# A change to a kernel

A Trainium2 kernel in raw Bass. Each change is traced through the code before it is run; then its result is given, and at the end why.

## The inputs

The reference program's inputs, by name, type and shape:

~~~text
x: float32 [16, 64, 512]
ctx_4096: float32 [16, 64, 512]
pos_BxS2: int32 [16, 64]
mask_BxSxS2_ik0: int32 [16, 64, 64]
L0_xattn_Wq: float32 [512, 4096]
L0_xattn_bq: float32 [4096]
L0_xattn_Wkv: float32 [512, 2048]
L0_xattn_bkv: float32 [2048]
L0_xattn_Wo: float32 [4096, 512]
L0_xattn_bo: float32 [512]
L0_ffn_W_base: float32 [512, 512]
L0_ffn_b_base: float32 [512]
L0_ffn_W_gate: float32 [8, 512]
L0_ffn_W_thr: float32 [1, 512]
L0_ffn_b_thr: float32 [1]
L0_ffn_A: float32 [8, 16, 512]
L0_ffn_B: float32 [8, 512, 16]
L1_xattn_Wq: float32 [512, 4096]
L1_xattn_Wk: float32 [512, 1024]
L1_xattn_Wv: float32 [512, 1024]
L1_xattn_Wo: float32 [4096, 512]
L1_ffn_W_res: float32 [16, 512]
L1_ffn_W_pre: float32 [4, 512]
L1_ffn_W_post: float32 [4, 512]
L1_ffn_H_res_base: float32 [4, 4]
L1_ffn_H_pre_base: float32 [4]
L1_ffn_H_post_base: float32 [4]
L1_ffn_gate: float32 [1]
L1_ffn_W_branch: float32 [128, 128]
~~~

## The kernel

This version passes the check below. Parts that the changes do not touch are left out, as marked.

~~~python
from contextlib import ExitStack
import numpy as np
import concourse.bass as bass
from concourse import mybir
ALU = mybir.AluOpType
ACT = mybir.ActivationFunctionType
AX = mybir.AxisListType
F32 = mybir.dt.float32
F32R = mybir.dt.float32r
I32 = mybir.dt.int32
U8 = mybir.dt.uint8
P = 128
B, S = 16, 64
D = 512
NT = B * S
TILES = NT // P
HALF = NT // 2
HT = TILES // 2
HB = B // 2
KC = D // P
GROUPS, GH, DH = 8, 4, 128
PAIRS = HB // 2
EXPERTS, RANK = 8, 16
STREAMS, CH = 4, 128
MAX_POS = 512
SCALE = 1.0 / float(np.sqrt(np.float32(DH)))
MASKED = float(np.float32(-1e9) * np.sqrt(np.float32(DH)))
LN_EPS = 1e-5
RMS_EPS = 1.1920929e-07
TAU = 0.1
CYCLES, INNER = 5, 9
RING = 6
FFN0_SET = GROUPS
L1_SET = GROUPS + 1
def bass_two_layers(nc, x_in_ap, ctx_t, pos, mask, wq0, bqkv0, wkv0, wo0, bo0, wbase_t, bbase, gates_t,
                    b_thr, a_t, b_mat, wq1, wk1, wv1, wo1, mix_t, mix_base, gate, w_branch, tables, out):
    with ExitStack() as ctx:
        def sb(name, shape, dt=F32):
            return ctx.enter_context(nc.sbuf_tensor(name, shape, dt))
        def sem(name):
            return ctx.enter_context(nc.semaphore(name))
# ... lines 42 to 46 left out
        wq_raw, wq_hi, wq_lo = sb("wq_raw", [P, KC, D]), sb("wq_hi", [P, KC, D], F32R), sb("wq_lo", [P, KC, D], F32R)
        wk_raw, wk_hi, wk_lo = sb("wk_raw", [P, KC, DH]), sb("wk_hi", [P, KC, DH], F32R), sb("wk_lo", [P, KC, DH], F32R)
        wv_raw, wv_hi, wv_lo = sb("wv_raw", [P, KC, DH]), sb("wv_hi", [P, KC, DH], F32R), sb("wv_lo", [P, KC, DH], F32R)
        wo_raw, wo_hi, wo_lo = sb("wo_raw", [P, GH, D]), sb("wo_hi", [P, GH, D], F32R), sb("wo_lo", [P, GH, D], F32R)
# ... lines 51 to 54 left out
        probs = sb("probs", [P, 2, HB, S])
        probs_t = sb("probs_t", [P, PAIRS, 2, GH * S])
# ... lines 57 to 61 left out
        cos = sb("cos", [P, NT])
        sin = sb("sin", [P, NT])
        rot = sb("rot", [P, 4, HALF])
        masked_out = sb("masked_out", [P, B, S], U8)
        masked_value = sb("masked_value", [P, 1])
        ident = sb("ident", [P, P])
# ... lines 68 to 76 left out
        logits = sb("logits", [P, TILES, 24])
# ... lines 78 to 81 left out
        ring = ctx.enter_context(nc.psum_tensor("ring", [P, RING, 512], F32))
        scores = ctx.enter_context(nc.psum_tensor("scores", [P, 2, 512], F32))
# ... lines 84 to 105 left out
        mix_ready, mix_out, mix_cols, mix_order = [sem(n) for n in ("mix_ready", "mix_out", "mix_cols", "mix_order")]
        pp_exp_in, pp_exp_out, pp_ready, gate_scalar = [
            sem(n) for n in ("pp_exp_in", "pp_exp_out", "pp_ready", "gate_scalar")]
        sink_order, sink_to_act, sink_from_act = sem("sink_order"), sem("sink_to_act"), sem("sink_from_act")
        pre_terms, pre_sum, pre_t_ready, pre_t_out, y_ready, y_out, y_terms, y_added = [
            sem(n) for n in ("pre_terms", "pre_sum", "pre_t_ready", "pre_t_out", "y_ready", "y_out", "y_terms", "y_added")]
        mixed, out_done = sem("mixed"), sem("out_done")
        att = [{n: sem(f"{n}{layer}") for n in (
            "scores_ready",
            "masked",
# ... lines 116 to 137 left out
        def layer_of(a):
            return 1 if a is att[1] else 0
        def bank(s, j):
            return ring[:, (15 * (s % 2) + j) % RING, :]
        def tok(t):
            return slice(t * P, (t + 1) * P)
        def half(h):
            return slice(h * HALF, (h + 1) * HALF)
        def qk_done(a):
            return a["qk_out"] if layer_of(a) else a["qk_read"]
        def probs_t_of(heads, second):
            rows = slice(S * second, S * second + S)
            return probs_t[rows, :, second, heads * P:(heads + 1) * P]
        q_by_seq = q[:].rearrange("p a n -> p (a n)").rearrange("p (b h s) -> p b h s", b=HB, h=GH)
        def by_seq(ap):
            return ap.rearrange("p (b s) -> p b s", s=S)
        def o_view(o, b):
            return o[:, :, tok(b)].rearrange("p h (b q) -> p b h q", b=2)
        z_nat_of = [q, rot, q, rot, q, wo_raw, wq_raw, wo_raw]
        Z, T, K = (rot[:, 2, i * P:(i + 1) * P].rearrange("p (t i j) -> p t i j", i=STREAMS, j=STREAMS) for i in range(3))
        lse = rot[:, 3, 0:2 * TILES * STREAMS].rearrange("p (a t n) -> p a t n", a=2, n=STREAMS)
        fac = rot[:, 3, 64:64 + 2 * TILES * STREAMS].rearrange("p (a t n) -> p a t n", a=2, n=STREAMS)
        red = rot[:, 3, 128:128 + 2 * TILES * STREAMS].rearrange("p (a t n) -> p a t n", a=2, n=STREAMS)
        def halves(ap, h):
            return ap[:, h * HT:(h + 1) * HT]
        def over_rows(ap):
            return ap.unsqueeze(2).broadcast_to([P, HT, STREAMS, STREAMS])
        def over_cols(ap):
            return ap.unsqueeze(3).broadcast_to([P, HT, STREAMS, STREAMS])
        def turned(ap):
            return ap.rearrange("p t i j -> p t j i")
        block = ctx.enter_context(nc.Block())
        @block.sync
        def _(sp):
# ... lines 172 to 178 left out
            def load_qkv(layer, g, split_sets):
                for raw, src, width, arrived, split in (
                        (wq_raw, wq_of[layer], D, wq_in, wq_lo_done),
                        (wk_raw, wk_of[layer], DH, wk_in, wk_lo_done),
                        (wv_raw, wv_of[layer], DH, wv_in, wv_lo_done)):
                    if split_sets is not None:
                        sp.wait_ge(split, split_sets)
                    sp.dma_start(raw[:], src[:, :, bass.ds(g * width, width)]).then_inc(arrived, 16)
            def load_qk_bias(g):
                sp.dma_start(qk_bias[:], bqkv0[:, bass.ds(g * (GH + 2), GH + 1)]).then_inc(qk_bias_in, 16)
            def load_v_bias(g):
                sp.dma_start(v_bias[:], bqkv0[:, bass.ds(g * (GH + 2) + GH, 2)]).then_inc(v_bias_in, 16)
            def load_wo(layer, g):
                sp.dma_start(wo_raw[:], wo_of[layer][:, bass.ds(g, 1), :, :].rearrange("p a h n -> p (a h) n")).then_inc(wo_in, 16)
# ... lines 193 to 209 left out
            sp.wait_ge(wq_lo_done, GROUPS)
            sp.dma_start(wq_raw[:], wbase_t.rearrange("(c p) n -> p c n", p=P)).then_inc(wq_in, 16)
            sp.wait_ge(wk_lo_done, GROUPS)
            sp.dma_start(wk_raw[:], a_t.rearrange("(c p) n -> p c n", p=P)).then_inc(wk_in, 16)
            sp.wait_ge(pads_made, 1)
            sp.dma_start(wv_raw[:, :, 0:EXPERTS + 1], gates_t.rearrange("(c p) n -> p c n", p=P)).then_inc(wv_in, 16)
            sp.wait_ge(wo_lo_done, GROUPS)
            sp.dma_start(wo_raw[:, 0, :], b_mat).then_inc(wo_in, 16)
            sp.wait_ge(bias_added, TILES)
            sp.dma_start(bias_row[:], bbase.partition_broadcast(P)).then_inc(row_in, 16)
            load_qkv(1, 0, L1_SET)
# ... lines 221 to 227 left out
            sp.dma_start(wk_raw[:, 0, :], w_branch).then_inc(wk_in, 16)
            sp.wait_ge(pads_made, 2)
            sp.dma_start(wv_raw[:, :, 0:24], mix_t.rearrange("(c p) n -> p c n", p=P)).then_inc(wv_in, 16)
            for t in range(TILES):
                sp.wait_ge(mixed, 16 * (t + 1))
                sp.dma_start(out_of[:, t, :], x[:, t, :]).then_inc(out_done, 16)
            sp.wait_ge(out_done, 16 * TILES)
        @block.tensor
        def _(pe):
            def split_product(dst, hi_a, lo_a, hi_b, lo_b, stop=True):
                n = len(hi_a)
                for c in range(n):
                    pe.matmul(dst, hi_a[c], hi_b[c], start=(c == 0), stop=False)
                    pe.matmul(dst, hi_a[c], lo_b[c], start=False, stop=False)
                    last = pe.matmul(dst, lo_a[c], hi_b[c], start=False, stop=stop and c == n - 1)
                return last
            def chunks(w, cols=slice(0, DH)):
                return [w[:, c, cols] for c in range(w.shape[1])]
            def norm_turn(m):
                for t in range(HT):
# ... lines 248 to 251 left out
                    for c in range(KC):
                        last = pe.transpose(dst[:, tok(c)], z_nat_of[m][:, t, tok(c)], ident[:])
                    last.then_inc(zt_ready, 1)
            def project_qk(a, s, h, dst_of, new_set=None, previous=None):
                if new_set is not None:
                    pe.wait_ge(wq_hi_done, new_set + 1)
# ... lines 258 to 271 left out
            def project_out(a, s, dst_of):
                for i in range(HT):
                    split_product(dst_of(7 + i), chunks(o_hi, tok(i)), chunks(o_lo, tok(i)),
                                  chunks(wo_hi, slice(0, D)), chunks(wo_lo, slice(0, D))).then_inc(a["op_ready"], 1)
# ... lines 276 to 362 left out
            for h in range(2):
# ... lines 364 to 393 left out
                for t in range(HT):
                    pe.matmul(base_bank[t], rot[:, 0, tok(t)], wo_raw[:, 0, :], start=False, stop=True)\
                        .then_inc(ffn_sum, 1)
            pe.wait_ge(ffn_added, TILES)
            attention(1)
            for h in range(2):
# ... lines 400 to 409 left out
                    mm = pe.transpose(ring[:, 4 + h, tok(t)], (k, v_t)[h][:, tok(t)], ident[:])
                mm.then_inc(mix_cols, 1)
            for h in range(2):
                pe.wait_ge(pre_sum, 2 * h + 2)
                for t in range(HT):
                    mm = pe.transpose(ring[:, 2 + h, tok(t)], rot[:, h, tok(t)], ident[:])
                mm.then_inc(pre_t_ready, 1)
                pe.wait_ge(pre_t_out, h + 1)
                pe.wait_ge(wk_in, 16 * (L1_SET + GROUPS + 1))
                for t in range(HT):
                    mm = pe.matmul(ring[:, h, tok(t)], cos[:, tok(HT * h + t)], wk_raw[:, 0, :], start=True, stop=True)
                mm.then_inc(y_ready, 1)
        @block.scalar
        def _(act):
            def norm_root(m):
                act.wait_ge(var_ready, m + 1)
                act.activation(rstd[:], rstd[:], ACT.Sqrt).then_inc(std_ready, 1)
            def norm_hi(m):
                for t in range(HT):
                    act.wait_ge(zt_ready, HT * m + t + 1)
                    act.activation(z_hi[:, :, tok(HT * (m % 2) + t)],
                                   scores[:, t % 2, :].rearrange("p (c n) -> p c n", c=KC), ACT.Copy)\
                        .then_inc(z_hi_ready, 1)
            def split_hi(raw, hi, arrived, loads, done):
                act.wait_ge(arrived, loads * 16)
                act.activation(hi[:], raw[:], ACT.Copy).then_inc(done, 1)
            def copy_qk(a, g, idx, parity):
                act.wait_ge(qk_bias_in, g * 16 + 16)
                for i in range(5):
# ... lines 439 to 443 left out
                    else:
                        act.activation(k[:], src, ACT.Identity, bias=qk_bias[:, GH:GH + 1]).then_inc(a["qk_read"], 1)
            def step(a, g, h, last=False):
                s = g * 2 + h
# ... lines 448 to 531 left out
            for h in range(2):
# ... lines 533 to 537 left out
                act.wait_ge(gate_exp_in, h + 1)
                act.activation(gate_w[:], gate_w[:], ACT.Exp).then_inc(gate_exp_out, 1)
            act.wait_ge(ffn_sum, 1 + HT)
            attention(1)
# ... lines 542 to 554 left out
            for h in range(2):
                act.wait_ge(mix_ready, h + 1)
                act.activation((k, v_t)[h][:], ring[:, 2 + h, :], ACT.Copy).then_inc(mix_out, 1)
            act.wait_ge(pp_exp_in, 1)
            lp = logits[:, :, 16:24]
            act.activation(lp, lp, ACT.Exp).then_inc(pp_exp_out, 1)
            act.activation(scalars[:, 1:2], scalars[:, 1:2], ACT.Exp, scale=-1.0).then_inc(gate_scalar, 1)
            act.wait_ge(pp_ready, 1)
            def sinkhorn_act():
                with act.Fori(0, CYCLES) as c:
                    for stage in range(2):
                        for h in range(2):
                            act.wait_ge(sink_to_act, c * 12 + stage * 4 + h + 1)
                            act.activation(halves(K, h), halves(T, h), ACT.Exp).then_inc(sink_from_act, 1)
                        for h in range(2):
                            act.wait_ge(sink_to_act, c * 12 + stage * 4 + 2 + h + 1)
                            r = halves(red[:, 1], h)
                            act.activation(r, r, ACT.Ln).then_inc(sink_from_act, 1)
                    for h in range(2):
                        act.wait_ge(sink_to_act, c * 12 + 8 + h + 1)
                        act.activation(halves(K, h), halves(T, h), ACT.Exp).then_inc(sink_from_act, 1)
                    for h in range(2):
                        act.wait_ge(sink_to_act, c * 12 + 10 + h + 1)
                        for a in range(2):
                            f = halves(fac[:, a], h)
                            act.activation(f, f, ACT.Ln).then_inc(sink_from_act, 1)
            def branch_terms(h):
                for t in range(HT):
                    tile = HT * h + t
                    for n in range(STREAMS):
                        last = act.activation(q[:, t, tok(n)], (wq_raw, wo_raw)[h][:, t, tok(n)], ACT.Copy,
                                              scale=logits[:, tile, 16 + n:17 + n])
                last.then_inc(pre_terms, 1)
            def branch_out(h):
                for t in range(HT):
                    tile = HT * h + t
                    for n in range(STREAMS):
                        last = act.activation(o_terms[:, t, tok(n)], sin[:, tok(tile)], ACT.Copy,
                                              scale=logits[:, tile, 20 + n:21 + n])
                last.then_inc(y_terms, 1)
            o_terms = probs_t[:].rearrange("p a b n -> p a (b n)")
            for h in range(2):
                if h:
                    act.wait_ge(pre_sum, 2)
                branch_terms(h)
            for h in range(2):
                act.wait_ge(pre_t_ready, h + 1)
                act.activation(cos[:, half(h)], ring[:, 2 + h, :], ACT.Copy).then_inc(pre_t_out, 1)
                act.wait_ge(y_ready, h + 1)
                act.activation(sin[:, half(h)], ring[:, h, :], ACT.Copy).then_inc(y_out, 1)
                act.wait_ge(y_out, h + 1)
                if h:
                    act.wait_ge(y_added, 1)
                branch_out(h)
            sinkhorn_act()
            for h in range(2):
                act.wait_ge(sink_to_act, CYCLES * 12 + h + 1)
                act.activation(halves(K, h), halves(T, h), ACT.Exp).then_inc(sink_from_act, 1)
        @block.gpsimd
        def _(pool):
            def split_lo(raw, hi, lo, hi_done, sets, done):
                pool.wait_ge(hi_done, sets)
                pool.tensor_tensor(lo[:], raw[:], hi[:], ALU.subtract).then_inc(done, 1)
            def add_bias(m):
                for t in range(HT):
                    tile = HT * (m % 2) + t
                    pool.wait_ge(z_nat_ready, HT * m + t + 1)
                    pool.tensor_tensor(x[:, tile, :], x[:, tile, :], bias_row[:], ALU.add).then_inc(bias_added, 1)
            def turn_add(a, idx, parity):
                for i in range(5):
                    b = (parity + i) % 2
                    pool.wait_ge(a["qk_read"], idx + i + 1)
                    pool.tensor_tensor(q_by_seq[:, :, i, :] if i < GH else by_seq(k[:]),
                                       by_seq(rot[:, b, :]), by_seq(rot[:, 2 + b, :]), ALU.add)\
                        .then_inc(a["qk_out"], 1)
            def step(a, g, h, last=False):
                s = g * 2 + h
                n = g + L1_SET * layer_of(a)
                n_wo = g + GROUPS * layer_of(a)
                for hp in range(2):
                    pool.wait_ge(a["row_inv"], s * 2 + hp + 1)
                    pool.tensor_tensor(probs[:, hp], probs[:, hp],
                                       row_inv_sb[:, hp, :].unsqueeze(2).broadcast_to([P, HB, S]), ALU.mult)\
# ... lines 638 to 668 left out
            split_lo(wv_raw, wv_hi, wv_lo, wv_hi_done, 1, wv_lo_done)
            pool.wait_ge(ctx_lo_done, 1)
            pool.memset(probs_t[:], 0.0).then_inc(zeros_made, 1)
            pool.wait_ge(row_in, 16)
            add_bias(0)
            add_bias(1)
            attention(0)
            pool.wait_ge(wv_lo_done, GROUPS)
            pool.memset(wv_raw[:], 0.0).then_inc(pads_made, 1)
            split_lo(wq_raw, wq_hi, wq_lo, wq_hi_done, FFN0_SET + 1, wq_lo_done)
            split_lo(wk_raw, wk_hi, wk_lo, wk_hi_done, FFN0_SET + 1, wk_lo_done)
            split_lo(wv_raw, wv_hi, wv_lo, wv_hi_done, FFN0_SET + 1, wv_lo_done)
            pool.wait_ge(row_in, 32)
            add_bias(2)
            add_bias(3)
# ... lines 684 to 686 left out
            attention(1)
            pool.wait_ge(wv_lo_done, L1_SET + GROUPS)
            pool.memset(wv_raw[:], 0.0).then_inc(pads_made, 1)
            split_lo(wv_raw, wv_hi, wv_lo, wv_hi_done, L1_SET + GROUPS + 1, wv_lo_done)
            for h in range(2):
                pool.wait_ge(pre_terms, h + 1)
                pool.tensor_tensor(q[:, :, 0:2 * P], q[:, :, 0:2 * P], q[:, :, 2 * P:], ALU.add).then_inc(pre_sum, 1)
                pool.wait_ge(pre_sum, 2 * h + 1)
                pool.tensor_tensor(rot[:, h, :].rearrange("p (t n) -> p t n", n=P), q[:, :, 0:P], q[:, :, P:2 * P], ALU.add)\
                    .then_inc(pre_sum, 1)
            for h in range(2):
                pool.wait_ge(y_terms, h + 1)
                pool.tensor_tensor(x[:, h * HT:(h + 1) * HT, :], x[:, h * HT:(h + 1) * HT, :],
                                   probs_t[:].rearrange("p a b n -> p a (b n)"), ALU.add).then_inc(y_added, 1)
        @block.vector
        def _(dve):
            def norm_nat(m):
                base = (2 * HT + 1) * m
                h = m % 2
                if m:
                    dve.wait_ge(norm_order, base)
                    dve.wait_ge(z_nat_ready, HT * m)
                if m == 6:
                    dve.wait_ge(wq_lo_done, L1_SET + GROUPS)
                if m == 7:
                    dve.wait_ge(wo_lo_done, 2 * GROUPS)
                for t in range(HT):
                    if m < 2:
                        dve.wait_ge(x_in[h], 16)
                    elif m in (2, 3):
                        dve.wait_ge(att[0]["o_added"], 8 * GROUPS - 2 * HT + HT * (h + 1))
                    elif m in (4, 5):
                        dve.wait_ge(ffn_added, HT * (h + 1))
                    else:
                        dve.wait_ge(att[1]["o_added"], 8 * GROUPS - 2 * HT + HT * (h + 1))
                    dve.bn_stats(stats[:, t, :], x[:, HT * h + t, :]).then_inc(norm_order, 1)
                for t in range(HT):
                    dve.wait_ge(norm_order, base + t + 1)
                    dve.bn_aggr(mean_var[:, t, :], stats[:, t, :]).then_inc(norm_order, 1)
                dve.wait_ge(norm_order, base + 2 * HT)
                dve.tensor_scalar(rstd[:], mean_var[:, :, 1], LN_EPS, None, ALU.add).then_inc(var_ready, 1)
                dve.wait_ge(std_ready, m + 1)
                dve.reciprocal(rstd[:], rstd[:]).then_inc(norm_order, 1)
                dve.wait_ge(norm_order, base + 2 * HT + 1)
                for t in range(HT):
                    ins = dve.tensor_scalar(z_nat_of[m][:, t, :], x[:, HT * h + t, :], mean_var[:, t, 0:1], rstd[:, t:t + 1],
                                            ALU.subtract, ALU.mult)
                    ins.then_inc(z_nat_ready, 1)
            def norm_lo(m):
                for t in range(HT):
                    dve.wait_ge(z_hi_ready, HT * m + t + 1)
                    cols = tok(HT * (m % 2) + t)
                    dve.tensor_tensor(z_lo[:, :, cols], scores[:, t % 2, :].rearrange("p (c n) -> p c n", c=KC),
                                      z_hi[:, :, cols], ALU.subtract).then_inc(z_split, 1)
# ... lines 741 to 751 left out
            def add_out(a, s, h_prev):
                for i in range(HT):
                    tile = HT * h_prev + i
                    dve.wait_ge(a["op_ready"], s * 4 - 4 + i + 1)
                    dve.tensor_tensor(x[:, tile, :], bank(1 - h_prev, 7 + i), x[:, tile, :], ALU.add).then_inc(a["o_added"], 1)
# ... lines 757 to 826 left out
            def one_hot(c):
                if c >= 2:
                    dve.wait_ge(onehot_used, c - 1)
                dve.tensor_scalar(rot[:, 2 * (c % 2):2 * (c % 2) + 2, :].rearrange("p a n -> p (a n)"), sin[:], pos_col[:, c:c + 1],
                                  None, ALU.is_equal).then_inc(onehot_ready, 1)
            def split_ctx_lo(h):
                raw = wo_raw[:] if h else probs_t[:].rearrange("p a b n -> p a (b n)")
                dve.wait_ge(ctx_hi_done, h + 1)
                dve.tensor_tensor(ctx_lo[:, :, half(h)], raw, ctx_hi[:, :, half(h)], ALU.subtract).then_inc(ctx_lo_done, 1)
# ... lines 836 to 853 left out
                def over_experts(ap):
                    return ap.broadcast_to([P, HT, EXPERTS])
# ... lines 856 to 890 left out
            for h in range(2):
# ... lines 892 to 898 left out
                for t in range(HT):
                    tile = HT * h + t
                    dve.wait_ge(ffn_sum, tile + 1)
                    dve.wait_ge(bias_added, TILES + tile + 1)
                    dve.tensor_tensor(x[:, tile, :], ring[:, (4, 5, 0, 1)[t], :], x[:, tile, :], ALU.add).then_inc(ffn_added, 1)
            attention(1)
            norm_lo(7)
            dve.wait_ge(sq_done, TILES)
            dve.tensor_scalar(rms[:], rms[:], 1.0 / D, RMS_EPS, ALU.mult, ALU.add).then_inc(ms_ready, 1)
            dve.wait_ge(rms_root, 1)
            dve.reciprocal(rms[:], rms[:]).then_inc(mix_order, 1)
            dve.wait_ge(mix_order, 1)
            for h in range(2):
                dve.wait_ge(mix_cols, h + 1)
                dve.tensor_tensor(halves(logits, h), ring[:, 4 + h, :].rearrange("p (t n) -> p t n", n=P)[:, :, 0:24],
                                  halves(rms, h).unsqueeze(2).broadcast_to([P, HT, 24]), ALU.mult).then_inc(mix_order, 1)
            dve.wait_ge(mix_order, 3)
            dve.tensor_tensor(logits[:], logits[:], mix_base_sb[:].unsqueeze(1).broadcast_to([P, TILES, 24]), ALU.add)\
                .then_inc(mix_order, 1)
            dve.wait_ge(mix_order, 4)
            lp = logits[:, :, 16:24].rearrange("p t (a n) -> p t a n", n=STREAMS)
            pp4 = pp[:].unsqueeze(3).broadcast_to([P, TILES, 2, STREAMS])
            dve.tensor_scalar(Z.rearrange("p t i j -> p t (i j)"), logits[:, :, 0:16], 1.0 / TAU, None, ALU.mult).then_inc(mix_order, 1)
            dve.memset(lse[:], 0.0).then_inc(sink_order, 1)
            dve.tensor_reduce(pp[:], lp, AX.X, ALU.max).then_inc(mix_order, 1)
            dve.wait_ge(mix_order, 6)
            dve.tensor_tensor(lp, lp, pp4, ALU.subtract).then_inc(pp_exp_in, 1)
            dve.wait_ge(pp_exp_out, 1)
            dve.tensor_reduce(pp[:], lp, AX.X, ALU.add).then_inc(mix_order, 1)
            dve.wait_ge(mix_order, 7)
            dve.reciprocal(pp[:], pp[:]).then_inc(mix_order, 1)
            dve.wait_ge(mix_order, 8)
            dve.tensor_tensor(lp, lp, pp4, ALU.mult).then_inc(pp_ready, 1)
            dve.wait_ge(gate_scalar, 1)
            dve.tensor_scalar(scalars[:, 1:2], scalars[:, 1:2], 1.0, None, ALU.add).then_inc(mix_order, 1)
            dve.wait_ge(mix_order, 9)
            dve.reciprocal(scalars[:, 1:2], scalars[:, 1:2]).then_inc(mix_order, 1)
            dve.wait_ge(mix_order, 10)
            dve.tensor_scalar(scalars[:, 2:3], scalars[:, 1:2], -1.0, 1.0, ALU.mult, ALU.add).then_inc(mix_order, 1)
            orders, acts = 120, 14
            def sinkhorn_cycle(c):
                levels = [0]
                def level(build, after_act=None, to_act=False):
                    for h in range(2):
                        if after_act is not None:
                            dve.wait_ge(sink_from_act, c * acts + after_act[h])
                        elif levels[0]:
                            dve.wait_ge(sink_order, c * orders + 2 * levels[0] + h)
                        else:
                            dve.wait_ge(sink_order, c * orders + 1)
                        build(h).then_inc(sink_to_act if to_act else sink_order, 1)
                    levels[0] += not to_act
                for side in range(2):
                    view = turned if side else (lambda ap: ap)
                    over, over_other = (over_rows, over_cols) if side else (over_cols, over_rows)
                    level(lambda h: dve.tensor_tensor(halves(T, h), halves(Z, h), over_other(halves(lse[:, 1 - side], h)), ALU.add))
                    level(lambda h: dve.tensor_reduce(halves(red[:, 0], h), view(halves(T, h)), AX.X, ALU.max))
                    level(lambda h: dve.tensor_tensor(halves(T, h), halves(T, h), over(halves(red[:, 0], h)), ALU.subtract),
                          to_act=True)
                    level(lambda h: dve.tensor_reduce(halves(red[:, 1], h), view(halves(K, h)), AX.X, ALU.add),
                          after_act=[4 * side + 1, 4 * side + 2], to_act=True)
                    level(lambda h: dve.scalar_tensor_tensor(out=halves(lse[:, side], h), in0=halves(red[:, 0], h), scalar=-1.0,
                                                             in1=halves(red[:, 1], h), op0=ALU.mult, op1=ALU.subtract),
                          after_act=[4 * side + 3, 4 * side + 4])
                level(lambda h: dve.tensor_tensor(halves(T, h), halves(T, h), over_rows(halves(red[:, 1], h)), ALU.subtract),
                      to_act=True)
                for it in range(INNER):
                    for side in range(2):
                        view = turned if side else (lambda ap: ap)
                        over_other = over_cols if side else over_rows
                        first = it == 0 and side == 0
                        if not first:
                            level(lambda h: dve.tensor_tensor(halves(T, h), halves(K, h), over_other(halves(fac[:, 1 - side], h)), ALU.mult))
                        level(lambda h: dve.tensor_reduce(halves(red[:, side], h), view(halves(K if first else T, h)), AX.X, ALU.add),
                              after_act=[9, 10] if first else None)
                        level(lambda h: dve.reciprocal(halves(fac[:, side], h), halves(red[:, side], h)),
                              to_act=it == INNER - 1 and side == 1)
                for side in range(2):
                    level(lambda h: dve.tensor_tensor(halves(lse[:, side], h), halves(lse[:, side], h), halves(fac[:, side], h), ALU.add),
                          after_act=[12, 14])
                assert 2 * levels[0] == orders
            dve.wait_ge(mix_order, 11)
            with dve.Fori(0, CYCLES) as c:
                sinkhorn_cycle(c)
            for h in range(2):
                dve.wait_ge(sink_order, orders * CYCLES + 1)
                dve.tensor_tensor(halves(T, h), halves(Z, h), over_cols(halves(lse[:, 0], h)), ALU.add).then_inc(sink_order, 1)
            for h in range(2):
                dve.wait_ge(sink_order, orders * CYCLES + h + 2)
                dve.tensor_tensor(halves(T, h), halves(T, h), over_rows(halves(lse[:, 1], h)), ALU.add).then_inc(sink_to_act, 1)
            dve.wait_ge(sink_from_act, acts * CYCLES + 2)
            H = K.rearrange("p t i j -> p t (i j)")
            dve.tensor_scalar(H, H, scalars[:, 1:2], None, ALU.mult).then_inc(mix_order, 1)
            dve.wait_ge(mix_order, 12)
            diagonal = H[:, :, 0:STREAMS * STREAMS:STREAMS + 1]
            dve.tensor_scalar(diagonal, diagonal, scalars[:, 2:3], None, ALU.add).then_inc(mix_order, 1)
            dve.wait_ge(mix_order, 13)
            dve.wait_ge(y_added, 2)
            for t in range(TILES):
                z = (wq_raw, wo_raw)[t // HT]
                for j in range(STREAMS):
                    for i in range(STREAMS):
                        count = (t * STREAMS + j) * STREAMS + i
                        if j:
                            dve.wait_ge(mixed, count - STREAMS + 1)
                        dve.scalar_tensor_tensor(out=x[:, t, tok(i)], in0=z[:, t % HT, tok(j)],
                                                 scalar=K[:, t, i, j:j + 1], in1=x[:, t, tok(i)],
                                                 op0=ALU.mult, op1=ALU.add).then_inc(mixed, 1)
def rotary_tables():
    inv = (np.float32(1.0) / np.float32(10000.0) ** (np.arange(0, DH, 2, dtype=np.float32) / np.float32(DH))).astype(np.float32)
    angle = np.arange(MAX_POS, dtype=np.float32)[:, None] * inv[None, :]
    c, s = np.cos(angle).astype(np.float32), np.sin(angle).astype(np.float32)
    return np.ascontiguousarray(np.concatenate([c, c, s, -s], axis=1))
def kernel(**inputs):
# ... lines 1013 to 1038 left out
    args = [nc.dram_tensor(name, v.shape, mybir.dt.from_np(v.dtype), kind="ExternalInput").ap() for name, v in arrays.items()]
    out = nc.dram_tensor("out_x", (NT, D), F32, kind="ExternalOutput").ap()
# ... lines 1041 to 1044 left out
~~~

## The check

Each version is built for the chip and then run in the instruction-level simulator with its race detector on. The run must end, and the outputs must be finite and agree with the reference within bounds. A version can fail by a data race, a semaphore race, a deadlock, NaN or inf, wrong values, a read of memory that it has not written, or a refusal by the build. The simulator fills memory that was never written with NaN and refuses most reads of bytes that still belong to an earlier tile.

## Change 1, to the kernel above

~~~diff
--- before.py
+++ after.py
@@ -28,7 +28,9 @@
 LN_EPS = 1e-5
 RMS_EPS = 1.1920929e-07
 TAU = 0.1
-CYCLES, INNER = 5, 9
+DVE_TILES, ACT_TILES = 4, 3
+SEGMENTS, ROUNDS, ROUND = 3, 4, 4
+START_LEVELS, SEGMENT_LEVELS = 5, 3 + 6 * ROUNDS * ROUND
 RING = 6
 FFN0_SET = GROUPS
 L1_SET = GROUPS + 1
@@ -107,9 +109,11 @@
         pp_exp_in, pp_exp_out, pp_ready, gate_scalar = [
             sem(n) for n in ("pp_exp_in", "pp_exp_out", "pp_ready", "gate_scalar")]
         sink_order, sink_to_act, sink_from_act = sem("sink_order"), sem("sink_to_act"), sem("sink_from_act")
-        pre_terms, pre_sum, pre_t_ready, pre_t_out, y_ready, y_out, y_terms, y_added = [
-            sem(n) for n in ("pre_terms", "pre_sum", "pre_t_ready", "pre_t_out", "y_ready", "y_out", "y_terms", "y_added")]
-        mixed, out_done = sem("mixed"), sem("out_done")
+        pre_sum, pre_t_ready, pre_t_out, y_ready, y_out, y_terms, y_added = [
+            sem(n) for n in ("pre_sum", "pre_t_ready", "pre_t_out", "y_ready", "y_out", "y_terms", "y_added")]
+        h_ready, mixed = sem("h_ready"), sem("mixed")
+        act_terms, act_sum, act_mixed = sem("act_terms"), sem("act_sum"), sem("act_mixed")
+        pool_order, out_done = sem("pool_order"), sem("out_done")
         att = [{n: sem(f"{n}{layer}") for n in (
             "scores_ready",
             "masked",
@@ -158,6 +162,12 @@
         lse = rot[:, 3, 0:2 * TILES * STREAMS].rearrange("p (a t n) -> p a t n", a=2, n=STREAMS)
         fac = rot[:, 3, 64:64 + 2 * TILES * STREAMS].rearrange("p (a t n) -> p a t n", a=2, n=STREAMS)
         red = rot[:, 3, 128:128 + 2 * TILES * STREAMS].rearrange("p (a t n) -> p a t n", a=2, n=STREAMS)
+        pool_terms = [cos[:].rearrange("p (j n) -> p j n", n=D), probs[:].rearrange("p a b k -> p a (b k)")]
+        sum_bank = [ring[:, b, :] for b in (4, 5, 2)]
+        def mix_terms(i):
+            return probs_t[:].rearrange("p a b n -> p a (b n)") if i % 2 else q[:]
+        def levels_done(c):
+            return c * (2 * SEGMENT_LEVELS) + 2 * START_LEVELS
         def halves(ap, h):
             return ap[:, h * HT:(h + 1) * HT]
         def over_rows(ap):
@@ -228,8 +238,13 @@
             sp.dma_start(wk_raw[:, 0, :], w_branch).then_inc(wk_in, 16)
             sp.wait_ge(pads_made, 2)
             sp.dma_start(wv_raw[:, :, 0:24], mix_t.rearrange("(c p) n -> p c n", p=P)).then_inc(wv_in, 16)
-            for t in range(TILES):
-                sp.wait_ge(mixed, 16 * (t + 1))
+            for t in (0, 4, 1, 7, 5, 2, 3, 6):
+                if t < DVE_TILES:
+                    sp.wait_ge(mixed, STREAMS * STREAMS * (t + 1))
+                elif t < DVE_TILES + ACT_TILES:
+                    sp.wait_ge(act_mixed, t - DVE_TILES + 1)
+                else:
+                    sp.wait_ge(pool_order, 5)
                 sp.dma_start(out_of[:, t, :], x[:, t, :]).then_inc(out_done, 16)
             sp.wait_ge(out_done, 16 * TILES)
         @block.tensor
@@ -410,7 +425,7 @@
                     mm = pe.transpose(ring[:, 4 + h, tok(t)], (k, v_t)[h][:, tok(t)], ident[:])
                 mm.then_inc(mix_cols, 1)
             for h in range(2):
-                pe.wait_ge(pre_sum, 2 * h + 2)
+                pe.wait_ge(pre_sum, 3 * h + 3)
                 for t in range(HT):
                     mm = pe.transpose(ring[:, 2 + h, tok(t)], rot[:, h, tok(t)], ident[:])
                 mm.then_inc(pre_t_ready, 1)
@@ -419,6 +434,11 @@
                 for t in range(HT):
                     mm = pe.matmul(ring[:, h, tok(t)], cos[:, tok(HT * h + t)], wk_raw[:, 0, :], start=True, stop=True)
                 mm.then_inc(y_ready, 1)
+            for i in range(ACT_TILES):
+                for j in range(STREAMS):
+                    pe.wait_ge(act_terms, STREAMS * i + j + 1)
+                    pe.matmul(sum_bank[i], ident[:], mix_terms(i)[:, j, :], start=(j == 0), stop=False)
+                pe.matmul(sum_bank[i], ident[:], x[:, DVE_TILES + i, :], start=False, stop=True).then_inc(act_sum, 1)
         @block.scalar
         def _(act):
             def norm_root(m):
@@ -559,57 +579,48 @@
             lp = logits[:, :, 16:24]
             act.activation(lp, lp, ACT.Exp).then_inc(pp_exp_out, 1)
             act.activation(scalars[:, 1:2], scalars[:, 1:2], ACT.Exp, scale=-1.0).then_inc(gate_scalar, 1)
-            act.wait_ge(pp_ready, 1)
-            def sinkhorn_act():
-                with act.Fori(0, CYCLES) as c:
-                    for stage in range(2):
-                        for h in range(2):
-                            act.wait_ge(sink_to_act, c * 12 + stage * 4 + h + 1)
-                            act.activation(halves(K, h), halves(T, h), ACT.Exp).then_inc(sink_from_act, 1)
-                        for h in range(2):
-                            act.wait_ge(sink_to_act, c * 12 + stage * 4 + 2 + h + 1)
-                            r = halves(red[:, 1], h)
-                            act.activation(r, r, ACT.Ln).then_inc(sink_from_act, 1)
-                    for h in range(2):
-                        act.wait_ge(sink_to_act, c * 12 + 8 + h + 1)
-                        act.activation(halves(K, h), halves(T, h), ACT.Exp).then_inc(sink_from_act, 1)
-                    for h in range(2):
-                        act.wait_ge(sink_to_act, c * 12 + 10 + h + 1)
-                        for a in range(2):
-                            f = halves(fac[:, a], h)
-                            act.activation(f, f, ACT.Ln).then_inc(sink_from_act, 1)
-            def branch_terms(h):
-                for t in range(HT):
-                    tile = HT * h + t
-                    for n in range(STREAMS):
-                        last = act.activation(q[:, t, tok(n)], (wq_raw, wo_raw)[h][:, t, tok(n)], ACT.Copy,
-                                              scale=logits[:, tile, 16 + n:17 + n])
-                last.then_inc(pre_terms, 1)
-            def branch_out(h):
-                for t in range(HT):
-                    tile = HT * h + t
-                    for n in range(STREAMS):
-                        last = act.activation(o_terms[:, t, tok(n)], sin[:, tok(tile)], ACT.Copy,
-                                              scale=logits[:, tile, 20 + n:21 + n])
-                last.then_inc(y_terms, 1)
-            o_terms = probs_t[:].rearrange("p a b n -> p a (b n)")
-            for h in range(2):
-                if h:
-                    act.wait_ge(pre_sum, 2)
-                branch_terms(h)
+            def mixed_out(i):
+                act.wait_ge(act_sum, i + 1)
+                act.activation(x[:, DVE_TILES + i, :], sum_bank[i], ACT.Copy).then_inc(act_mixed, 1)
+            def exp_k(h):
+                return act.activation(halves(K, h), halves(T, h), ACT.Exp)
+            for side in range(2):
+                for h in range(2):
+                    act.wait_ge(sink_to_act, 4 * side + h + 1)
+                    exp_k(h).then_inc(sink_from_act, 1)
+                for h in range(2):
+                    act.wait_ge(sink_to_act, 4 * side + 2 + h + 1)
+                    r = halves(red[:, 1], h)
+                    act.activation(r, r, ACT.Ln).then_inc(sink_from_act, 1)
+            def refresh(c):
+                for h in range(2):
+                    act.wait_ge(sink_order, levels_done(c) - 1 + h)
+                    f = fac[:, :, h * HT:(h + 1) * HT]
+                    act.activation(f, f, ACT.Ln).then_inc(sink_from_act, 1)
+                for h in range(2):
+                    act.wait_ge(sink_to_act, 8 + c * 2 + h + 1)
+                    exp_k(h).then_inc(sink_from_act, 1)
+            refresh(0)
             for h in range(2):
                 act.wait_ge(pre_t_ready, h + 1)
                 act.activation(cos[:, half(h)], ring[:, 2 + h, :], ACT.Copy).then_inc(pre_t_out, 1)
                 act.wait_ge(y_ready, h + 1)
                 act.activation(sin[:, half(h)], ring[:, h, :], ACT.Copy).then_inc(y_out, 1)
-                act.wait_ge(y_out, h + 1)
-                if h:
-                    act.wait_ge(y_added, 1)
-                branch_out(h)
-            sinkhorn_act()
-            for h in range(2):
-                act.wait_ge(sink_to_act, CYCLES * 12 + h + 1)
-                act.activation(halves(K, h), halves(T, h), ACT.Exp).then_inc(sink_from_act, 1)
+            with act.Fori(1, SEGMENTS) as c:
+                refresh(c)
+            act.wait_ge(h_ready, 1)
+            for i in range(ACT_TILES):
+                tile = DVE_TILES + i
+                if i >= 2:
+                    act.wait_ge(act_sum, i - 1)
+                for j in range(STREAMS):
+                    for n in range(STREAMS):
+                        last = act.activation(mix_terms(i)[:, j, tok(n)], wo_raw[:, tile - HT, tok(j)], ACT.Copy,
+                                              scale=K[:, tile, n, j:j + 1])
+                    last.then_inc(act_terms, 1)
+                if i:
+                    mixed_out(i - 1)
+            mixed_out(ACT_TILES - 1)
         @block.gpsimd
         def _(pool):
             def split_lo(raw, hi, lo, hi_done, sets, done):
@@ -688,16 +699,44 @@
             pool.wait_ge(wv_lo_done, L1_SET + GROUPS)
             pool.memset(wv_raw[:], 0.0).then_inc(pads_made, 1)
             split_lo(wv_raw, wv_hi, wv_lo, wv_hi_done, L1_SET + GROUPS + 1, wv_lo_done)
+            pool.wait_ge(pp_ready, 1)
             for h in range(2):
-                pool.wait_ge(pre_terms, h + 1)
+                if h:
+                    pool.wait_ge(pre_sum, 3)
+                by_stream = (wq_raw, wo_raw)[h][:].rearrange("p t (n c) -> p t n c", c=P)
+                pool.tensor_tensor(q[:].rearrange("p t (n c) -> p t n c", c=P), by_stream,
+                                   halves(logits, h)[:, :, 16:20].unsqueeze(3).broadcast_to([P, HT, STREAMS, P]), ALU.mult)\
+                    .then_inc(pre_sum, 1)
+                pool.wait_ge(pre_sum, 3 * h + 1)
                 pool.tensor_tensor(q[:, :, 0:2 * P], q[:, :, 0:2 * P], q[:, :, 2 * P:], ALU.add).then_inc(pre_sum, 1)
-                pool.wait_ge(pre_sum, 2 * h + 1)
+                pool.wait_ge(pre_sum, 3 * h + 2)
                 pool.tensor_tensor(rot[:, h, :].rearrange("p (t n) -> p t n", n=P), q[:, :, 0:P], q[:, :, P:2 * P], ALU.add)\
                     .then_inc(pre_sum, 1)
             for h in range(2):
+                pool.wait_ge(y_out, h + 1)
+                if h:
+                    pool.wait_ge(y_added, 1)
+                pool.tensor_tensor(probs_t[:].rearrange("p a b (n c) -> p a (b n) c", c=P),
+                                   sin[:, half(h)].rearrange("p (t c) -> p t c", c=P).unsqueeze(2).broadcast_to([P, HT, STREAMS, P]),
+                                   halves(logits, h)[:, :, 20:24].unsqueeze(3).broadcast_to([P, HT, STREAMS, P]), ALU.mult)\
+                    .then_inc(y_terms, 1)
                 pool.wait_ge(y_terms, h + 1)
                 pool.tensor_tensor(x[:, h * HT:(h + 1) * HT, :], x[:, h * HT:(h + 1) * HT, :],
                                    probs_t[:].rearrange("p a b n -> p a (b n)"), ALU.add).then_inc(y_added, 1)
+            last = TILES - 1
+            pool.wait_ge(h_ready, 1)
+            for i, terms in enumerate(pool_terms):
+                pool.tensor_tensor(terms.rearrange("p j (i c) -> p j i c", c=P),
+                                   wo_raw[:, last - HT, i * 2 * P:(i + 1) * 2 * P].rearrange("p (j c) -> p j c", c=P)
+                                   .unsqueeze(2).broadcast_to([P, 2, STREAMS, P]),
+                                   K[:, last, :, 2 * i:2 * i + 2].rearrange("p i j -> p j i").unsqueeze(3)
+                                   .broadcast_to([P, 2, STREAMS, P]), ALU.mult).then_inc(pool_order, 1)
+            pool.wait_ge(pool_order, 2)
+            pool.tensor_tensor(pool_terms[0], pool_terms[0], pool_terms[1], ALU.add).then_inc(pool_order, 1)
+            pool.wait_ge(pool_order, 3)
+            pool.tensor_tensor(pool_terms[0][:, 0], pool_terms[0][:, 0], pool_terms[0][:, 1], ALU.add).then_inc(pool_order, 1)
+            pool.wait_ge(pool_order, 4)
+            pool.tensor_tensor(x[:, last, :], x[:, last, :], pool_terms[0][:, 0], ALU.add).then_inc(pool_order, 1)
         @block.vector
         def _(dve):
             def norm_nat(m):
@@ -919,89 +958,87 @@
             lp = logits[:, :, 16:24].rearrange("p t (a n) -> p t a n", n=STREAMS)
             pp4 = pp[:].unsqueeze(3).broadcast_to([P, TILES, 2, STREAMS])
             dve.tensor_scalar(Z.rearrange("p t i j -> p t (i j)"), logits[:, :, 0:16], 1.0 / TAU, None, ALU.mult).then_inc(mix_order, 1)
-            dve.memset(lse[:], 0.0).then_inc(sink_order, 1)
+            dve.memset(fac[:], 1.0).then_inc(mix_order, 1)
             dve.tensor_reduce(pp[:], lp, AX.X, ALU.max).then_inc(mix_order, 1)
-            dve.wait_ge(mix_order, 6)
+            dve.wait_ge(mix_order, 7)
             dve.tensor_tensor(lp, lp, pp4, ALU.subtract).then_inc(pp_exp_in, 1)
             dve.wait_ge(pp_exp_out, 1)
             dve.tensor_reduce(pp[:], lp, AX.X, ALU.add).then_inc(mix_order, 1)
-            dve.wait_ge(mix_order, 7)
+            dve.wait_ge(mix_order, 8)
             dve.reciprocal(pp[:], pp[:]).then_inc(mix_order, 1)
-            dve.wait_ge(mix_order, 8)
+            dve.wait_ge(mix_order, 9)
             dve.tensor_tensor(lp, lp, pp4, ALU.mult).then_inc(pp_ready, 1)
             dve.wait_ge(gate_scalar, 1)
             dve.tensor_scalar(scalars[:, 1:2], scalars[:, 1:2], 1.0, None, ALU.add).then_inc(mix_order, 1)
-            dve.wait_ge(mix_order, 9)
+            dve.wait_ge(mix_order, 10)
             dve.reciprocal(scalars[:, 1:2], scalars[:, 1:2]).then_inc(mix_order, 1)
-            dve.wait_ge(mix_order, 10)
+            dve.wait_ge(mix_order, 11)
             dve.tensor_scalar(scalars[:, 2:3], scalars[:, 1:2], -1.0, 1.0, ALU.mult, ALU.add).then_inc(mix_order, 1)
-            orders, acts = 120, 14
-            def sinkhorn_cycle(c):
-                levels = [0]
-                def level(build, after_act=None, to_act=False):
+            def level(after, levels, done, build):
+                for h in range(2):
+                    dve.wait_ge(after, levels * 2 - 1 + h)
+                    build(h).then_inc(done, 1)
+            dve.wait_ge(mix_order, 12)
+            for side in range(2):
+                view = turned if side else (lambda ap: ap)
+                over = over_rows if side else over_cols
+                src = T if side else Z
+                if side:
+                    level(sink_order, 2, sink_order,
+                          lambda h: dve.tensor_tensor(halves(T, h), halves(Z, h), over_cols(halves(lse[:, 0], h)), ALU.add))
+                    level(sink_order, 3, sink_order,
+                          lambda h: dve.tensor_reduce(halves(red[:, 0], h), turned(halves(T, h)), AX.X, ALU.max))
+                else:
                     for h in range(2):
-                        if after_act is not None:
-                            dve.wait_ge(sink_from_act, c * acts + after_act[h])
-                        elif levels[0]:
-                            dve.wait_ge(sink_order, c * orders + 2 * levels[0] + h)
-                        else:
-                            dve.wait_ge(sink_order, c * orders + 1)
-                        build(h).then_inc(sink_to_act if to_act else sink_order, 1)
-                    levels[0] += not to_act
+                        dve.tensor_reduce(halves(red[:, 0], h), halves(Z, h), AX.X, ALU.max).then_inc(sink_order, 1)
+                level(sink_order, 3 * side + 1, sink_to_act,
+                      lambda h: dve.tensor_tensor(halves(T, h), halves(src, h), over(halves(red[:, 0], h)), ALU.subtract))
+                level(sink_from_act, 2 * side + 1, sink_to_act,
+                      lambda h: dve.tensor_reduce(halves(red[:, 1], h), view(halves(K, h)), AX.X, ALU.add))
+                level(sink_from_act, 2 * side + 2, sink_order,
+                      lambda h: dve.scalar_tensor_tensor(out=halves(lse[:, side], h), in0=halves(red[:, 0], h), scalar=-1.0,
+                                                         in1=halves(red[:, 1], h), op0=ALU.mult, op1=ALU.subtract))
+            def iteration(base):
                 for side in range(2):
                     view = turned if side else (lambda ap: ap)
-                    over, over_other = (over_rows, over_cols) if side else (over_cols, over_rows)
-                    level(lambda h: dve.tensor_tensor(halves(T, h), halves(Z, h), over_other(halves(lse[:, 1 - side], h)), ALU.add))
-                    level(lambda h: dve.tensor_reduce(halves(red[:, 0], h), view(halves(T, h)), AX.X, ALU.max))
-                    level(lambda h: dve.tensor_tensor(halves(T, h), halves(T, h), over(halves(red[:, 0], h)), ALU.subtract),
-                          to_act=True)
-                    level(lambda h: dve.tensor_reduce(halves(red[:, 1], h), view(halves(K, h)), AX.X, ALU.add),
-                          after_act=[4 * side + 1, 4 * side + 2], to_act=True)
-                    level(lambda h: dve.scalar_tensor_tensor(out=halves(lse[:, side], h), in0=halves(red[:, 0], h), scalar=-1.0,
-                                                             in1=halves(red[:, 1], h), op0=ALU.mult, op1=ALU.subtract),
-                          after_act=[4 * side + 3, 4 * side + 4])
-                level(lambda h: dve.tensor_tensor(halves(T, h), halves(T, h), over_rows(halves(red[:, 1], h)), ALU.subtract),
-                      to_act=True)
-                for it in range(INNER):
-                    for side in range(2):
-                        view = turned if side else (lambda ap: ap)
-                        over_other = over_cols if side else over_rows
-                        first = it == 0 and side == 0
-                        if not first:
-                            level(lambda h: dve.tensor_tensor(halves(T, h), halves(K, h), over_other(halves(fac[:, 1 - side], h)), ALU.mult))
-                        level(lambda h: dve.tensor_reduce(halves(red[:, side], h), view(halves(K if first else T, h)), AX.X, ALU.add),
-                              after_act=[9, 10] if first else None)
-                        level(lambda h: dve.reciprocal(halves(fac[:, side], h), halves(red[:, side], h)),
-                              to_act=it == INNER - 1 and side == 1)
-                for side in range(2):
-                    level(lambda h: dve.tensor_tensor(halves(lse[:, side], h), halves(lse[:, side], h), halves(fac[:, side], h), ALU.add),
-                          after_act=[12, 14])
-                assert 2 * levels[0] == orders
-            dve.wait_ge(mix_order, 11)
-            with dve.Fori(0, CYCLES) as c:
-                sinkhorn_cycle(c)
-            for h in range(2):
-                dve.wait_ge(sink_order, orders * CYCLES + 1)
-                dve.tensor_tensor(halves(T, h), halves(Z, h), over_cols(halves(lse[:, 0], h)), ALU.add).then_inc(sink_order, 1)
-            for h in range(2):
-                dve.wait_ge(sink_order, orders * CYCLES + h + 2)
-                dve.tensor_tensor(halves(T, h), halves(T, h), over_rows(halves(lse[:, 1], h)), ALU.add).then_inc(sink_to_act, 1)
-            dve.wait_ge(sink_from_act, acts * CYCLES + 2)
-            H = K.rearrange("p t i j -> p t (i j)")
-            dve.tensor_scalar(H, H, scalars[:, 1:2], None, ALU.mult).then_inc(mix_order, 1)
-            dve.wait_ge(mix_order, 12)
-            diagonal = H[:, :, 0:STREAMS * STREAMS:STREAMS + 1]
-            dve.tensor_scalar(diagonal, diagonal, scalars[:, 2:3], None, ALU.add).then_inc(mix_order, 1)
-            dve.wait_ge(mix_order, 13)
+                    over_other = over_cols if side else over_rows
+                    level(sink_order, base + 3 * side, sink_order,
+                          lambda h: dve.tensor_tensor(halves(T, h), halves(K, h), over_other(halves(fac[:, 1 - side], h)), ALU.mult))
+                    level(sink_order, base + 3 * side + 1, sink_order,
+                          lambda h: dve.tensor_reduce(halves(red[:, side], h), view(halves(T, h)), AX.X, ALU.add))
+                    level(sink_order, base + 3 * side + 2, sink_order,
+                          lambda h: dve.reciprocal(halves(fac[:, side], h), halves(red[:, side], h)))
+            with dve.Fori(0, SEGMENTS) as c:
+                base = c * SEGMENT_LEVELS + START_LEVELS
+                level(sink_from_act, c * 2 + 5, sink_order,
+                      lambda h: dve.tensor_tensor(lse[:, :, h * HT:(h + 1) * HT], lse[:, :, h * HT:(h + 1) * HT],
+                                                  fac[:, :, h * HT:(h + 1) * HT], ALU.add))
+                level(sink_order, base + 1, sink_order,
+                      lambda h: dve.tensor_tensor(halves(T, h), halves(Z, h), over_cols(halves(lse[:, 0], h)), ALU.add))
+                level(sink_order, base + 2, sink_to_act,
+                      lambda h: dve.tensor_tensor(halves(T, h), halves(T, h), over_rows(halves(lse[:, 1], h)), ALU.add))
+                level(sink_from_act, c * 2 + 6, sink_order, lambda h: dve.memset(halves(fac[:, 1], h), 1.0))
+                with dve.Fori(0, ROUNDS) as r:
+                    for i in range(ROUND):
+                        iteration(c * SEGMENT_LEVELS + (r * (6 * ROUND) + (START_LEVELS + 3 + 6 * i)))
+            done = START_LEVELS + SEGMENTS * SEGMENT_LEVELS
+            iteration(done)
+            level(sink_order, done + 6, sink_order,
+                  lambda h: dve.tensor_tensor(halves(K, h), halves(T, h), over_rows(halves(fac[:, 1], h)), ALU.mult))
+            level(sink_order, done + 7, sink_order,
+                  lambda h: dve.tensor_scalar(halves(K, h), halves(K, h), scalars[:, 1:2], None, ALU.mult))
+            dve.wait_ge(sink_order, 2 * (done + 8))
             dve.wait_ge(y_added, 2)
-            for t in range(TILES):
-                z = (wq_raw, wo_raw)[t // HT]
+            diagonal = K.rearrange("p t i j -> p t (i j)")[:, :, 0:STREAMS * STREAMS:STREAMS + 1]
+            dve.tensor_scalar(diagonal, diagonal, scalars[:, 2:3], None, ALU.add).then_inc(h_ready, 1)
+            dve.wait_ge(h_ready, 1)
+            for t in range(DVE_TILES):
                 for j in range(STREAMS):
                     for i in range(STREAMS):
                         count = (t * STREAMS + j) * STREAMS + i
                         if j:
                             dve.wait_ge(mixed, count - STREAMS + 1)
-                        dve.scalar_tensor_tensor(out=x[:, t, tok(i)], in0=z[:, t % HT, tok(j)],
+                        dve.scalar_tensor_tensor(out=x[:, t, tok(i)], in0=wq_raw[:, t, tok(j)],
                                                  scalar=K[:, t, i, j:j + 1], in1=x[:, t, tok(i)],
                                                  op0=ALU.mult, op1=ALU.add).then_inc(mixed, 1)
 def rotary_tables():
~~~

### Trace

1. The diff in order.
 - Constants: `CYCLES, INNER` go; `DVE_TILES, ACT_TILES = 4, 3`, `SEGMENTS, ROUNDS, ROUND = 3, 4, 4`, `START_LEVELS = 5`, `SEGMENT_LEVELS = 3 + 96 = 99` come.
 - Semaphores: `pre_terms` goes; `h_ready`, `act_terms`, `act_sum`, `act_mixed`, `pool_order` come.
 - Views: `pool_terms` on `cos` and `probs`, `sum_bank` on ring banks 4, 5, 2, `mix_terms` on `q` and `probs_t`, `levels_done`.
 - SP: output order 0, 4, 1, 7, 5, 2, 3, 6 with three kinds of wait.
 - PE: `pre_sum` threshold 3h+3; identity matmuls into `sum_bank`.
 - ACT: new Sinkhorn partner, branch scaling removed, mixing of tiles 4 to 6.
 - Pool: branch scaling in `q` and `probs_t`, mixing of tile 7.
 - DVE: `fac` memset instead of `lse`, new Sinkhorn loops, mixing of tiles 0 to 3.

2. `mix_order` on DVE. Increments: rms 1, logits halves 2 and 3, base 4, `Z` 5, `fac` memset 6, `pp` max 7. `wait_ge(mix_order, 7)` covers the max. The sum gives 8, reciprocal 9, `scalars` 10, 11, 12, each preceded by the matching wait. The loop starts behind `wait_ge(mix_order, 12)`. Every count agrees.

3. Start phase, side 0. Two reduces of `Z` give `sink_order` 1, 2. `level(sink_order, 1, sink_to_act, ...)` waits 1, 2 and makes `sink_to_act` 1, 2. ACT waits `4 * side + h + 1` = 1, 2 and makes `sink_from_act` 1, 2. DVE waits 1, 2, reduces `K`, and makes `sink_to_act` 3, 4. ACT's `Ln` gives 3, 4; DVE waits 3, 4 and writes `lse[:, 0]` at `sink_order` 3, 4.
 Side 1: waits 3, 4 give 5, 6; waits 5, 6 give 7, 8; the subtract waits 7, 8 and gives `sink_to_act` 5, 6. ACT exp gives 5, 6; the sum gives `sink_to_act` 7, 8; Ln gives 7, 8; `lse[:, 1]` gives `sink_order` 9, 10. That is five levels, as `START_LEVELS` says.

4. Is `lse` read unwritten, now that its memset is gone? Side 0 reduces and subtracts from `Z` only; side 1 reads only `lse[:, 0]`. Both sides are written by `out=halves(lse[:, side], h)` before the segment's add. The question closes.

5. Segment 0. ACT `refresh(0)` waits `levels_done(0) - 1 + h` = 9, 10; its Ln over `fac`, set to 1.0 by the memset, gives 9, 10. DVE `level(sink_from_act, 5, ...)` waits 9, 10 and gives `sink_order` 11, 12. `base + 1` = 6 waits 11, 12 and gives 13, 14. `base + 2` = 7 waits 13, 14 and gives `sink_to_act` 9, 10. ACT waits `8 + 0 + h + 1` = 9, 10 and gives from_act 11, 12. `level(sink_from_act, 6, ...)` waits 11, 12; the memset of `fac[:, 1]` gives `sink_order` 15, 16, level 8.
 First iteration has base 5+3 = 8 and waits 15, 16. Middle trip r=2, i=1: base 48+14 = 62, and nine iterations earlier give 8+54 = 62. Last, r=3, i=3: base 72+26 = 98, ending at level 104 = 5+99.

6. Segments 1 and 2. `levels_done(1)` = 208, so ACT waits 207, 208, the last pair of level 104. DVE waits from_act 13, 14, made by `refresh(1)`. For c=2, `levels_done` is 406 = 2*203 and from_act is 17, 18. After the loops `done` = 302. `iteration(done)` ends at 308, the `fac` product at 309, the scale at 310; `wait_ge(sink_order, 2 * (done + 8))` = 620 is reached.

7. Overwrites inside the loop. `T` is rewritten at side 1 after the reciprocal level, which itself waited on the reduce reading `T`. `fac[:, side]` is rewritten after the product that read it. `fac[:, 1]` is memset after the add read it, through two levels and ACT's exp. ACT overwrites `K` only after `sink_to_act`, behind all `K` products. Waiting on the odd count for h=0 is right, since the halves are disjoint. `red[:, 1]` at side 1 is rewritten after `lse[:, 0]` read it at 3, 4. No unordered access.

8. Values. The removed code made 5 cycles of one log iteration plus 9 inner ones, 50 in all. The new code makes 1 + 3*16 + 1 = 50. `fac[:, 0]` holds a stale log at a segment start, but side 0 reads only `fac[:, 1]`, reset to 1.0, then rewrites `fac[:, 0]`. After the final iteration `T` is `K` times `fac[:, 0]` over columns, and `halves(T, h), over_rows(halves(fac[:, 1], h))` completes the product. Can 16 linear rounds overflow? After row then column normalisation, each column sum is at most 4, so row sums stay at least 1/4 and factors move by small ratios. This holds.

9. Pool branch work. It waits `pp_ready`, which follows DVE's waits on `mix_cols`, behind PE's attention reads of `q`, and behind the DVE writes of `wq_raw` and `wo_raw`. h=0 gives `pre_sum` 1, 2, 3 with waits 1, 2; h=1 waits 3, then 4, 5, ending at 6. PE waits 3 and 6. Operands are SBUF views, with no PSUM, as the Trainium skill's GPSIMD reference requires. That page also warns that consecutive Pool instructions do not synchronise its cores; each dependent pair here carries a semaphore wait anyway.

10. `probs_t` and `sin`. Pool waits `y_out` h+1, and for h=1 `y_added` 1 before overwriting. `(n c)` with c=128 splits 256 into 2, so `(b n)` is 4 with a uniform step of 128. `y_terms` h+1 guards the add. `y_added` reaches 2.

11. Cycle of waits? DVE segment 1 needs ACT `refresh(1)`, which sits behind both `pre_t_ready` and `y_ready`. Those need PE, which needs Pool's `pre_sum` and ACT's `pre_t_out`. Pool waits `pp_ready`, already issued by DVE. h=1 of PE does not need `y_added`. DVE waits `y_added` only after the segments, and Pool needs `y_out` only. No cycle.

12. ACT and PE mixing. DVE increments `h_ready` after `y_added` 2, so `q`, `probs_t` and `x` are settled. For i=0, `q[:, j, n]` gets z_j times `K[:, 4, n, j]`; `act_terms` runs 1 to 4. PE waits 1 to 4, opens with `start=(j == 0)`, adds `x[:, 4, :]`, closes, and gives `act_sum` 1. i=1 uses `probs_t` and 5 to 8; i=2 waits `act_sum` 1 before rewriting `q`, then 9 to 12. Each product has 512 fp32 columns, one bank.
 Bank conflict? `mixed_out(0)` reads bank 4 while PE fills 5; `mixed_out(1)` reads 5 while PE fills 2. Bank 2 was last read into `cos` before `pre_t_out`, and banks 4 and 5 by DVE before `h_ready`. `x` is overwritten only after `act_sum`, which also covers PE's read. Each bank has one accumulation group, so the zero-region rule of the Trainium skill's PSUM page is kept.

13. Pool tile 7. `cos` was last read by PE before `y_ready`, hence before `y_out` 2, which Pool waited. The earlier uses of `probs` are behind `pp_ready`. The views have shape [P, 2, 4, 128]; `i * 2 * P` and `K[:, last, :, 2 * i:2 * i + 2]` both select streams 2i and 2i+1. `pool_order` gives 2, 3, 4, 5 with waits 2, 3, 4.

14. SP and DVE. DVE reaches `mixed` 64, and SP asks 16, 32, 48, 64; `act_mixed` 1, 2, 3; `pool_order` 5. All eight tiles are stored. DVE reads `wq_raw[:, t]`, t below 4, and `wait_ge(mixed, count - STREAMS + 1)` still guards each re-add.

15. Builder. Nested `Fori` and thresholds such as `(c * 99 + 5) * 2 - 1 + h` are sums and products by constants; the Trainium skill says that bass expressions are lowered to register operations, without showing which. Parts of `attention`, `step` and `kernel` are left out, as is the declaration of `q`; its earlier use with `ident[:]` in a transpose agrees with fp32.

16. Weighing. No fault was found. The riskiest new access is ACT's reuse of `q` at i=2, closed by `act.wait_ge(act_sum, i - 1)`; next is Pool's write into `cos`, closed by `pool.wait_ge(y_out, h + 1)`. The remaining doubt is the nested loop's register expressions. The forecast is a pass.

Verdict before the run: it passes the check (chance of passing: 88 in 100).

### Result

The version passed the check.

## Why change 1 passed

A near version failed with a data race:

~~~text
RaceCondition: Single-core race (core 0)
WRITE(rot) without proper synchronization with prior op READ(rot) which is PE instruction #5209, but this WRITE is only synchronized with PE instructions through #5208.
Prior Instruction I-2838 :  PE Matmult wait:S[pre_sum]>=2 out=[dt.float32@ring_set+1024:[[3072, 128], [1, 128]]] in=[dt.float32@ident_set:[[128, 128], [1, 128]], dt.float32@rot_set:[[2048, 128], [1, 128]]] start_tensor_calc=True stop_tensor_calc=True is_transpose=True tile_size=(128, 128) tile_position=(0, 0) 
[cut]
~~~

From that version to this one:

~~~diff
--- before.py
+++ after.py
@@ -426,5 +426,5 @@
                 mm.then_inc(mix_cols, 1)
             for h in range(2):
-                pe.wait_ge(pre_sum, 2 * h + 2)
+                pe.wait_ge(pre_sum, 3 * h + 3)
                 for t in range(HT):
                     mm = pe.transpose(ring[:, 2 + h, tok(t)], rot[:, h, tok(t)], ident[:])
~~~

The easiest place to break was PE's read of `rot[:, h, :]`. Pool used to raise `pre_sum` twice per half. It now raises it three times: the `ALU.mult` into `q`, the add inside `q`, then the add into `rot[:, h, :]`. Half 0 therefore reaches 3 and half 1 reaches 6 only when `rot` is written, and `pe.wait_ge(pre_sum, 3 * h + 3)` asks for exactly 3 and 6.

The near version kept `2 * h + 2`. For h=0 that is 2, met by the add inside `q`, before the increment of the write to `rot[:, 0, :]`. The message shows this transpose: `wait:S[pre_sum]>=2`, reading `rot_set`, output at `ring_set+1024`, which is bank 2, so h=0, t=0. The other access is a `WRITE(rot)` that is synchronized with PE only through #5208, while the read is #5209. The writer's own line is cut; it is likely Pool's add into `rot[:, 0, :]`. For h=1 the old wait of 4 is met by the multiply alone, also too early; that failure was not run separately.

In the kernel before the change, `2 * h + 2` was right because the scaling was counted on `pre_terms` by ACT, leaving two `pre_sum` increments per half. The deciding rule, that a wait must reach a count that is met only once the producer has finished, follows from the code; the message confirms the unordered pair.

On a chip. No chip run of this version is shown, and a pass in the simulator leaves that open.

The trace in hindsight. The forecast was right. Step 9 decided it: it counts `pre_sum` 1, 2, 3 for h=0, ending at 6 for h=1, and matches them to PE's 3 and 6. Step 16 ranks the reuse of `q` and the write into `cos` as riskiest, while the near version broke at the `pre_sum` threshold that step 9 had closed. The pass settles step 15's doubt about nested `Fori` expressions for the build and the simulator. Step 8's "factors move by small ratios" was an estimate; the pass supports it only for the inputs tested. Steps 9 and 13 lean on left-out lines for the earlier uses of `q` and `probs`.

To carry over. When work moves to another engine and its increment joins an existing semaphore, recount the increments per trip and check that every consumer's threshold, on every engine, reaches the increment of the write it reads.
